# A change to a kernel

A Trainium2 kernel in raw Bass. Each change is traced through the code before it is run; then its result is given, and at the end why.

## The inputs

From the reference program:

~~~python
kernel_name = 'mk_dlrm_tower_d1_rec_r8_636a32'
~~~

The reference program's inputs, by name, type and shape:

~~~text
dense_ctx: float32 [512, 16]
ids: int32 [512, 27]
tbl_0: float32 [1250, 128]
tbl_1: float32 [12500, 128]
tbl_2: float32 [125000, 128]
tbl_3: float32 [1000, 128]
tbl_4: float32 [1000, 128]
tbl_5: float32 [1250, 128]
tbl_6: float32 [1250, 128]
tbl_7: float32 [1000, 128]
tbl_8: float32 [1000, 128]
tbl_9: float32 [1250, 128]
tbl_10: float32 [1250, 128]
tbl_11: float32 [12500, 128]
tbl_12: float32 [1000, 128]
tbl_13: float32 [1000, 128]
tbl_14: float32 [12500, 128]
tbl_15: float32 [12500, 128]
tbl_16: float32 [1000, 128]
tbl_17: float32 [1250, 128]
tbl_18: float32 [1250, 128]
tbl_19: float32 [1000, 128]
tbl_20: float32 [1000, 128]
tbl_21: float32 [1250, 128]
tbl_22: float32 [12500, 128]
tbl_23: float32 [1250, 128]
tbl_24: float32 [12500, 128]
tbl_25: float32 [1250, 128]
tbl_26: float32 [1000, 128]
W_top1: float32 [367, 512]
b_top1: float32 [512]
W_top2: float32 [512, 256]
b_top2: float32 [256]
W_top3: float32 [256, 1]
~~~

## The kernel

This version passes the check below. Lines that stand in the diff are not repeated here, as marked.

~~~python
from contextlib import ExitStack
import concourse.bass as bass
from concourse import mybir
F32 = mybir.dt.float32
F32R = mybir.dt.float32r
I32 = mybir.dt.int32
U32 = mybir.dt.uint32
ALU = mybir.AluOpType
ACT = mybir.ActivationFunctionType
P = 128
QUAD = 32
QUADS = P // QUAD
BANK = 512
TGROUP = 4
EXACT_ROWS = 4096
# ... lines 16 to 29 stand in the diff
def pair_place(lower, upper, features):
    low = low_columns(features)
    if upper > low:
        return (upper - low - 1) % QUADS, lower, (upper - low - 1) // QUADS
    return (upper - 1) // (TILES - 1), moved_row(features) + lower, (upper - 1) % (TILES - 1)
def moved_row(features):
    return features - 1 - QUADS
def slot_order(features):
    return list(PICKED) + [t for t in range(features) if t not in PICKED]
def dlrm_tower(nc, ids, ids_picked, dense, picked, gathered, w1, b1, w2, b2, w3, out):
    K = len(picked)
    F = K + len(gathered)
    CHUNKS = ids.shape[1]
    DROWS, B = dense.shape[1:]
    D = gathered[0].shape[1]
    H1 = w1.shape[2]
    H2 = w2.shape[2]
# ... lines 47 to 53 stand in the diff
    HOT = [sum(PER_ROW[:p]) for p in range(NSETS + 1)]
    MOST = max(PER_ROW)
    SET_OF = [p for p in range(NSETS) for _ in range(WIDTH[p])]
    BLOCKS = P // QUADS
# ... lines 58 to 64 stand in the diff
    PER_QUADRANT = TILES - 1
    MOVES = -(-LOW // PER_QUADRANT)
    assert 0 < LOW <= QUADS * PER_QUADRANT and MOVED + LOW <= QUAD and CHUNKS == ROWBUFS + 1 == 4
    assert w1.shape[1] == TILES
    LATE = F - QUADS
    EARLY_GROUPS = -(-(LATE - K) // TGROUP)
    GROUP_STARTS = [K + -(-(LATE - K) * q // EARLY_GROUPS) for q in range(EARLY_GROUPS + 1)] + [F]
    GROUPS = list(zip(GROUP_STARTS[:-1], GROUP_STARTS[1:]))
    NG = len(GROUPS)
# ... lines 74 to 81 stand in the diff
        def ps(name, shape):
            return ctx.enter_context(nc.psum_tensor(name, shape, F32))
        def sem(name):
# ... lines 85 to 90 stand in the diff
        w3_sb = sb("w3_sb", [P, OB2])
# ... lines 92 to 109 stand in the diff
        acc = ps("acc", [P, 4, BANK])
        wide = ps("wide", [P, 2, BANK])
        tp = ps("tp", [P, 2, TGROUP, P])
        s_ids = sem("s_ids")
        s_idsp = sem("s_idsp")
        s_w1 = sem("s_w1")
        s_w2 = sem("s_w2")
        s_small = sem("s_small")
        s_dense = sem("s_dense")
        s_y = sem("s_y")
        s_rownum = sem("s_rownum")
        s_table = [sem(f"s_table{i}") for i in range(TABLEBUFS)]
        s_gath = [[sem(f"s_gath{c}_{q}") for q in range(NG)] for c in range(CHUNKS)]
        s_zeroident = sem("s_zeroident")
        s_ident = sem("s_ident")
        s_cleared = sem("s_cleared")
        s_idsf = sem("s_idsf")
        s_chooser = sem("s_chooser")
        s_spread = sem("s_spread")
        s_wanted = sem("s_wanted")
        s_onehot = sem("s_onehot")
# ... lines 131 to 144 stand in the diff
        s_h1 = sem("s_h1")
        s_h1out = [sem(f"s_h1out{i}") for i in range(2)]
        s_h2 = sem("s_h2")
        s_h2out = [sem(f"s_h2out{i}") for i in range(2)]
        s_yacc = sem("s_yacc")
        s_yout = sem("s_yout")
        def h1_order(c):
            return (0, 1, 2, 3) if c % 2 == 0 else (2, 3, 0, 1)
        def h1_bank(o):
            return acc[:, o, 0:P]
        def h2_bank(c, o):
            return h1_bank(h1_order(c)[o])
        def y_bank(c):
            return h2_bank(c, 0)[0:1]
        def h1_done(c, o):
            return c * OB1 + h1_order(c).index(o) + 1
        def h1_left(c, o):
# ... lines 162 to 169 stand in the diff
            return c * P + s * BLOCKS + g
        def of_sample(c, s, g, a, b):
            return embT[:, sample(c, s, g):sample(c, s, g) + 1, a:b].rearrange("d o t -> d (o t)")
        def emb_out(copy, n):
            c, (a, b) = n // NG, GROUPS[n % NG]
            return copy(embT[:, c * P:(c + 1) * P, a:b], tp[:, n % 2, 0:b - a, :].rearrange("d t b -> d b t"))
        def end_out(copy, bank):
            a = LATE + HALF * bank
            return copy(embT[:, LASTC * P:(LASTC + 1) * P, a:a + HALF],
                        tp[:, bank, 0:HALF, :].rearrange("d t b -> d b t"))
        def columns_out(copy, c, h, s, rows_of, tiles):
            b0 = s * BLOCKS + h * REGION
            for j in range(QUADS):
                last = copy(pairs[QUAD * j:QUAD * j + rows_of.shape[0], c, tiles, b0:b0 + REGION],
# ... lines 184 to 205 stand in the diff
            def load_table(i):
                if i >= TABLEBUFS:
                    sp.wait_ge(s_low, i - TABLEBUFS + 1)
                k = PER_ROW[SET_OF[i]]
                rows_of = picked[i].rearrange("(p k) d -> p k d", k=k)
                cut = PR // 16 * 16
                for a, b in ((0, cut), (cut, PR)):
                    sp.dma_start(table[a:b, i % TABLEBUFS, 0:k, :], rows_of[a:b]).then_inc(s_table[i % TABLEBUFS], 16)
            sp.dma_start(idx[:, :, :], ids).then_inc(s_ids, 16)
            sp.dma_start(ids_int[:, :], ids_picked).then_inc(s_idsp, 16)
            for i in range(K):
                load_table(i)
            sp.dma_start(w3_sb[:, :], w3).then_inc(s_small, 16)
            sp.dma_start(b1_sb[:, :], b1).then_inc(s_small, 16)
            sp.dma_start(b2_sb[:, :], b2).then_inc(s_small, 16)
            sp.wait_ge(s_cleared, 1)
            for j in range(QUADS):
# ... lines 223 to 229 stand in the diff
                for j in range(MOVES):
                    u0, u1 = PER_QUADRANT * j, min(PER_QUADRANT * (j + 1), LOW)
                    at = QUAD * j + MOVED
                    sp.dma_start(pairs[at:at + u1, c, 0:u1 - u0, :],
                                 stage[0:u1, c % 2, u0:u1, :]).then_inc(s_moved[c % 2], 16)
            def store_y(c):
                sp.wait_ge(s_yout, c + 1)
# ... lines 237 to 252 stand in the diff
                                    base=0, pattern=[[-1, P]], channel_multiplier=1).then_inc(s_ident, 1)
            pool.wait_ge(s_ids, 16)
            for c in range(CHUNKS):
                if c == ROWBUFS:
                    pool.wait_ge(s_tp, NG)
                for q, (a, b) in enumerate(GROUPS):
                    for t in range(a - K, b - K):
                        pool.indirect_dma_start(
                            rows[:, c % ROWBUFS, t, :], None, gathered[t],
                            bass.IndirectOffsetOnAxis(ap=idx[:, c, t:t + 1].bitcast(U32), axis=0),
                        ).then_inc(s_gath[c][q], 16)
        @block.tensor
        def _(pe):
            def spread(p):
# ... lines 267 to 273 stand in the diff
                def times(part, t, k, start, stop):
                    return nc.tensor.matmul(acc[:, pick_bank(p, t), :], part[:, p % 2, t, k, :],
                                            onehot[:, (HOT[p] + k) % HOTBUFS, t, :], start=start, stop=stop)
                if p >= 2:
                    pe.wait_ge(s_pickout, p - 1)
                first = HIGHS_FIRST if p == 0 else 1
                for t in range(WIDTH[p]):
                    pe.wait_ge(s_high, FIRST[p] + t + 1)
                    for k in range(first):
                        if t == 0:
                            pe.wait_ge(s_onehot, HOT[p] + k + 1)
                        times(high, t, k, k == 0, False)
                for t in range(WIDTH[p]):
                    pe.wait_ge(s_low, FIRST[p] + t + 1)
                    for k in range(first):
                        last = times(low, t, k, False, False)
                        if t == WIDTH[p] - 1:
                            last.then_inc(s_used, 1)
                for k in range(first, PER_ROW[p]):
                    pe.wait_ge(s_onehot, HOT[p] + k + 1)
                    for t in range(WIDTH[p]):
# ... lines 295 to 319 stand in the diff
                if n >= 2:
                    pe.wait_ge(s_emb[n % 2], n // 2)
                for t in range(a, b):
                    last = nc.tensor.transpose(tp[:, n % 2, t - a, :], rows[:, c % ROWBUFS, t - K, :], ident[:, :])
                last.then_inc(s_tp, 1)
            def last_transposes():
                pe.wait_ge(s_gath[LASTC][NG - 1], 16 * (F - LATE))
                for t in range(LATE, F):
                    bank = (t - LATE) // HALF
                    if t == LATE + HALF * bank:
                        pe.wait_ge(s_emb[bank], (END + 1 - bank) // 2)
                    last = nc.tensor.transpose(tp[:, bank, (t - LATE) % HALF, :], rows[:, LASTC % ROWBUFS, t - K, :],
                                               ident[:, :])
                    if t == LATE + HALF * bank + HALF - 1:
# ... lines 334 to 347 stand in the diff
                for g in range(part * (REGION // 2), (part + 1) * (REGION // 2)):
                    for s in range(QUADS):
                        last = nc.tensor.matmul(products(h, columns)[QUAD * s:QUAD * s + columns, g, :],
                                                of_sample(c, s, h * REGION + g, 0, columns),
                                                of_sample(c, s, h * REGION + g, 1, columns + 1), start=True, stop=True)
                if part == 1:
                    last.then_inc(s_gram, 1)
            def late_gram(h, part):
                for e in range(2):
                    pe.wait_ge(s_embend[e], 1)
                    pe.wait_ge(s_pairs[e], REGIONS * LASTC + h + 1)
                for g in range(part * (REGION // 2), (part + 1) * (REGION // 2)):
                    for s in range(QUADS):
                        last = nc.tensor.matmul(products(h, F - LATE)[QUAD * s:QUAD * s + F - 1, g, :],
                                                of_sample(LASTC, s, h * REGION + g, 0, F - 1),
                                                of_sample(LASTC, s, h * REGION + g, LATE, F), start=True, stop=True)
                if part == 1:
                    last.then_inc(s_lategram, 1)
            def layer1_tiles(c, o, tiles):
                for r in tiles:
                    last = nc.tensor.matmul(h1_bank(o), w1_sb[:, r, o * P:(o + 1) * P], pairs[:, c, r, :],
                                            start=(r == 0), stop=(r == TILES - 1))
                if r == TILES - 1:
# ... lines 371 to 377 stand in the diff
                    pe.wait_ge(s_yout, c)
                elif o == before[1]:
                    pe.wait_ge(s_h2out[1], c)
                else:
                    pe.wait_ge(s_h1out[o % 2], h1_left(c - 1, o))
            def layer1(c, blocks):
                pe.wait_ge(s_moved[c % 2], moved_count(c))
# ... lines 385 to 390 stand in the diff
                    i = order[n]
                    pe.wait_ge(s_h1out[i % 2], h1_left(c, i))
                    for o in range(OB2):
                        if n == 0 and o == 1:
                            pe.wait_ge(s_h1out[order[1] % 2], h1_left(c, order[1]))
                        last = nc.tensor.matmul(h2_bank(c, o), w2_sb[:, i, o * P:(o + 1) * P],
                                                h1[:, c % 2, i, :], start=(n == 0), stop=(n == OB1 - 1))
                        if n == OB1 - 1:
                            last.then_inc(s_h2, 1)
            def layer3(c):
                for i in range(OB2):
                    pe.wait_ge(s_h2out[i], c + 1)
                    last = nc.tensor.matmul(y_bank(c), w3_sb[:, i:i + 1], h2[:, c % 2, i, :],
                                            start=(i == 0), stop=(i == OB2 - 1))
                last.then_inc(s_yacc, 1)
# ... lines 406 to 474 stand in the diff
            for e in range(2):
                pe.wait_ge(s_late[e], REGIONS)
            for o in h1_order(LASTC):
                layer1_tiles(LASTC, o, range(TILES - 1, TILES))
            layer2(LASTC)
            layer3(LASTC)
        @block.vector
        def _(dve):
            def one_hot(p, k):
                n = HOT[p] + k
# ... lines 485 to 491 stand in the diff
                k = PER_ROW[p]
                dve.wait_ge(s_high, i + 1)
                if p >= 2:
                    dve.wait_ge(s_used, HOT[p - 1])
                nc.vector.tensor_tensor(low[:, p % 2, t, 0:k, :], table[:, i % TABLEBUFS, 0:k, :],
                                        high[:, p % 2, t, 0:k, :].bitcast(F32), ALU.subtract).then_inc(s_low, 1)
            def transposed(n):
                dve.wait_ge(s_tp, n + 1)
                emb_out(nc.vector.tensor_copy, n).then_inc(s_emb[n % 2], 1)
            def gram_out(c, h):
# ... lines 502 to 508 stand in the diff
                        dve.wait_ge(s_h1, h1_done(c, o))
                        nc.vector.tensor_scalar(h1[:, c % 2, o, :], h1_bank(o), b1_sb[:, o:o + 1], 0.0,
                                                ALU.add, ALU.max).then_inc(s_h1out[0], 1)
            def h2_block(c):
                dve.wait_ge(s_h2, c * OB2 + 1)
                nc.vector.tensor_scalar(h2[:, c % 2, 0, :], h2_bank(c, 0), b2_sb[:, 0:1], 0.0,
                                        ALU.add, ALU.max).then_inc(s_h2out[0], 1)
            def y_row(c):
                dve.wait_ge(s_yacc, c + 1)
# ... lines 518 to 528 stand in the diff
                for k in range(hots_first):
                    one_hot(p, k)
                for t in range(WIDTH[p]):
                    split_low(FIRST[p] + t)
                for k in range(hots_first, PER_ROW[p]):
                    one_hot(p, k)
            dve.wait_ge(s_cleared, 1)
            dve.wait_ge(s_small, 48)
            gram_out(0, 0)
# ... lines 538 to 562 stand in the diff
            h1_blocks(LASTC, h1_order(LASTC))
            h2_block(LASTC)
            y_row(LASTC)
        @block.scalar
        def _(act):
            def split_high(i):
                p, t = SET_OF[i], i - FIRST[SET_OF[i]]
                k = PER_ROW[p]
                act.wait_ge(s_table[i % TABLEBUFS], 32 * (i // TABLEBUFS + 1))
                if p >= 2:
                    act.wait_ge(s_used, HOT[p - 1])
                nc.scalar.copy(high[:, p % 2, t, 0:k, :], table[:, i % TABLEBUFS, 0:k, :]).then_inc(s_high, 1)
            def wanted_out(p):
                act.wait_ge(s_spread, p + 1)
                if p >= 2:
                    act.wait_ge(s_onehot, HOT[p - 1])
                nc.scalar.copy(wanted[:, p % 2, 0:WIDTH[p], :], wide[0:PR, 0:WIDTH[p], :]).then_inc(s_wanted, 1)
            def picked_out(p):
                act.wait_ge(s_used, HOT[p + 1])
                bank = pick_bank(p, 0)
# ... lines 583 to 596 stand in the diff
            def gram_out(c, h):
# ... lines 598 to 604 stand in the diff
                        act.wait_ge(s_h1, h1_done(c, o))
                        nc.scalar.activation(h1[:, c % 2, o, :], h1_bank(o), ACT.Relu,
                                             bias=b1_sb[:, o:o + 1]).then_inc(s_h1out[1], 1)
            def h2_block(c):
                act.wait_ge(s_h2, c * OB2 + 2)
                nc.scalar.activation(h2[:, c % 2, 1, :], h2_bank(c, 1), ACT.Relu,
                                     bias=b2_sb[:, 1:2]).then_inc(s_h2out[1], 1)
            wanted_out(0)
            for t in range(WIDTH[0]):
                split_high(t)
            wanted_out(1)
# ... lines 616 to 652 stand in the diff
                act.wait_ge(s_lategram, h + 1)
                late_out(nc.scalar.copy, LASTC, h, (2, 3)).then_inc(s_late[1], 1)
            h1_blocks(LASTC, h1_order(LASTC))
            h2_block(LASTC)
def kernel(**inputs):
    import numpy as np
    import concourse.bacc as bacc
    from concourse.bass_utils import run_bass_kernel_spmd
    ids, dense, w1 = inputs["ids"], inputs["dense_ctx"], inputs["W_top1"]
    B, F = ids.shape
    h1 = w1.shape[1]
    drows = dense.shape[1] // QUADS
    order = slot_order(F)
    slot_of = {t: n for n, t in enumerate(order)}
    placed = np.zeros((QUADS, QUAD, TILES, h1), w1.dtype)
    pair = 0
    for t in range(F):
        for u in range(t + 1, F):
            lower, upper = sorted((slot_of[t], slot_of[u]))
            placed[pair_place(lower, upper, F)] = w1[pair]
            pair += 1
    placed[:, QUAD - drows:, TILES - 1] = w1[pair:].reshape(QUADS, drows, h1)
    K = len(PICKED)
    laid = {
        "ids": ids[:, order[K:]].reshape(B // P, P, F - K).transpose(1, 0, 2),
        "ids_picked": ids[:, order[:K]].T,
        "dense": dense.T.reshape(QUADS, drows, B),
        "w1": placed.reshape(P, TILES, h1),
        "b1": inputs["b_top1"].reshape(-1, P).T,
        "w2": inputs["W_top2"].reshape(h1 // P, P, -1).transpose(1, 0, 2),
        "b2": inputs["b_top2"].reshape(-1, P).T,
        "w3": inputs["W_top3"].reshape(-1, P).T,
    }
    for t in range(F):
        laid[f"tbl_{t}"] = inputs[f"tbl_{t}"]
    nc = bacc.Bacc("TRN2", target_bir_lowering=False, num_devices=1)
    arrays, ap = {}, {}
    for name, a in laid.items():
        a = np.ascontiguousarray(a)
        arrays[f"in_{name}_dram"] = a
        ap[name] = nc.dram_tensor(f"in_{name}_dram", a.shape, mybir.dt.from_np(a.dtype), kind="ExternalInput").ap()
    out = nc.dram_tensor("out_y_dram", (B // P, 1, P), F32, kind="ExternalOutput").ap()
    tables = [ap[f"tbl_{t}"] for t in order]
    dlrm_tower(nc, ap["ids"], ap["ids_picked"], ap["dense"], tables[:K], tables[K:],
               ap["w1"], ap["b1"], ap["w2"], ap["b2"], ap["w3"], out)
    r = run_bass_kernel_spmd(nc, [arrays], core_ids=[0])
    return r.results[0]["out_y_dram"].reshape(B, 1)
~~~

## The check

Each version is built for the chip and then run in the instruction-level simulator with its race detector on. The run must end, and the outputs must be finite and agree with the reference within bounds. A version can fail by a data race, a semaphore race, a deadlock, NaN or inf, wrong values, a read of memory that it has not written, or a refusal by the build. The simulator fills memory that was never written with NaN and refuses most reads of bytes that still belong to an earlier tile.

## Change 1, to the kernel above

~~~diff
--- before.py
+++ after.py
@@ -16,14 +16,14 @@
 ROWBUFS = 3
 WARMUP = 6
 WARM_AGAIN = 4
-TABLEBUFS = 4
-HOTBUFS = 10
+TABLEBUFS = 3
+HOTBUFS = 16
 HIGHS_FIRST = 4
 HOTS_FIRST = 2
 TILES = 4
 PAIR = 2
-SPLIT_LAST = True
-SETS = ((3, 4), (7, 8), (12, 13), (16, 19), (20, 26), (0,))
+HALVED = 2
+SETS = ((3, 4), (7, 8), (12, 13), (16, 19), (20, 26))
 PICKED = tuple(t for tables in SETS for t in tables)
 def low_columns(features):
     return features - 1 - QUADS * TILES
@@ -47,7 +47,7 @@
     OB1, OB2 = H1 // P, H2 // P
     PR = 125
     NSETS = len(SETS)
-    LASTSET = NSETS - 1
+    WHOLE = NSETS - HALVED
     WIDTH = [len(tables) for tables in SETS]
     FIRST = [sum(WIDTH[:p]) for p in range(NSETS)]
     PER_ROW = [picked[FIRST[p]].shape[0] // PR for p in range(NSETS)]
@@ -58,7 +58,7 @@
     REGION = 16
     REGIONS = BLOCKS // REGION
     assert D == P and B == CHUNKS * P == BANK and F <= QUAD - DROWS and OB1 == 4 and OB2 == 2
-    assert max(WIDTH) <= PAIR and PER_ROW[LASTSET] <= HOTBUFS
+    assert min(PER_ROW) == MOST and max(WIDTH) <= PAIR and HOT[NSETS] - HOT[WHOLE] <= HOTBUFS and HALVED == 2
     assert all(picked[i].shape[0] == PR * PER_ROW[SET_OF[i]] <= EXACT_ROWS for i in range(K))
     LOW = low_columns(F)
     MOVED = moved_row(F)
@@ -74,8 +74,8 @@
     END = CHUNKS * NG - 1
     LASTC = CHUNKS - 1
     HALF = (F - LATE) // 2
-    WHILE_PICKING = (1, 3, 5, 6, 8)
-    assert NG == 4 and LOW <= K and max(b - a for a, b in GROUPS) <= TGROUP and NSETS == 6
+    WHILE_PICKING = (1, 3, 5, 6, 7)
+    assert NG == 5 and LOW <= K and max(b - a for a, b in GROUPS) <= TGROUP and NSETS == 5
     with ExitStack() as ctx:
         def sb(name, shape, dt=F32, within=ctx):
             return within.enter_context(nc.sbuf_tensor(name, shape, dt))
@@ -85,6 +85,8 @@
             return ctx.enter_context(nc.semaphore(name))
         idx = sb("idx", [P, CHUNKS, F - K], I32)
         rows = sb("rows", [P, ROWBUFS, F - K, D])
+        with ExitStack() as loading:
+            ids_int = sb("ids_int", [K, B], I32, within=loading)
         embT = sb("embT", [P, B, F])
         pairs = sb("pairs", [P, CHUNKS, TILES, P])
         ident = sb("ident", [P, P])
@@ -92,18 +94,17 @@
         b1_sb = sb("b1_sb", [P, OB1])
         b2_sb = sb("b2_sb", [P, OB2])
         with ExitStack() as picking:
-            rownum = [sb(f"rownum{p}", [PR, PER_ROW[p]], within=picking) for p in (0, LASTSET)]
-            ids_int = sb("ids_int", [K, B], I32, within=picking)
+            table = sb("table", [PR, TABLEBUFS, MOST, D], within=picking)
             ids_f = sb("ids_f", [K, B], F32R, within=picking)
-            chooser = sb("chooser", [K, K, P], F32R, within=picking)
+            chooser = sb("chooser", [K, K], F32R, within=picking)
+            rownum = sb("rownum", [PR, MOST], within=picking)
             wanted = sb("wanted", [PR, 2, PAIR, B], within=picking)
-            table = sb("table", [PR, TABLEBUFS, MOST, D], within=picking)
             high = sb("high", [PR, 2, PAIR, MOST, D], F32R, within=picking)
             low = sb("low", [PR, 2, PAIR, MOST, D], F32R, within=picking)
             onehot = sb("onehot", [PR, HOTBUFS, PAIR, B], F32R, within=picking)
-        stage = sb("stage", [LOW, 2, LOW, P])
         w1_sb = sb("w1_sb", [P, TILES, H1])
         w2_sb = sb("w2_sb", [P, OB1, H2])
+        stage = sb("stage", [LOW, 2, LOW, P])
         h1 = sb("h1", [P, 2, OB1, P])
         h2 = sb("h2", [P, 2, OB2, P])
         y_sb = sb("y_sb", [1, B])
@@ -131,14 +132,15 @@
         s_high = sem("s_high")
         s_low = sem("s_low")
         s_used = sem("s_used")
-        s_lasthalf = sem("s_lasthalf")
+        s_half = sem("s_half")
         s_pickout = sem("s_pickout")
-        s_lastout = sem("s_lastout")
+        s_halfout = sem("s_halfout")
         s_tp = sem("s_tp")
         s_emb = [sem(f"s_emb{i}") for i in range(2)]
         s_embend = [sem(f"s_embend_{e}") for e in ("dve", "act")]
         s_gram = sem("s_gram")
         s_pairs = [sem(f"s_pairs_{e}") for e in ("dve", "act")]
+        s_stage = [sem(f"s_stage_{e}") for e in ("dve", "act")]
         s_lategram = sem("s_lategram")
         s_late = [sem(f"s_late_{e}") for e in ("dve", "act")]
         s_moved = [sem(f"s_moved{i}") for i in range(2)]
@@ -162,8 +164,10 @@
             return 2 * c + h1_order(c).index(o) // 2 + 1
         def moved_count(c):
             return 16 * MOVES * (c // 2 + 1)
-        def pick_bank(p, t, half=0):
-            return PAIR * ((p + half) % 2) + t
+        def pick_bank(p, t):
+            return PAIR * (p % 2) + t
+        def half_done(p, half):
+            return HALVED * half + p - WHOLE + 1
         def products(h, columns):
             return wide[:, h, 0:REGION * columns].rearrange("p (g n) -> p g n", g=REGION)
         def sample(c, s, g):
@@ -184,22 +188,25 @@
                             rows_of[:, :, j:j + QUADS * (tiles.stop - tiles.start - 1) + 1:QUADS]
                             .rearrange("p g r -> p r g"))
             return last
-        def pairs_out(copy, c, h, strips, tiles):
-            columns = LOW + QUADS * tiles
+        def stage_out(copy, c, h, s, columns):
+            b0 = s * BLOCKS + h * REGION
+            return copy(stage[:, c % 2, :, b0:b0 + REGION],
+                        products(h, columns)[QUAD * s:QUAD * s + LOW, :, 0:LOW].rearrange("p g r -> p r g"))
+        def pairs_out(copy, c, h, strips):
             for s in strips:
-                rows_of = products(h, columns)[QUAD * s:QUAD * s + columns]
-                columns_out(copy, c, h, s, rows_of[:, :, LOW:columns], slice(0, tiles))
-                b0 = s * BLOCKS + h * REGION
-                last = copy(stage[:, c % 2, :, b0:b0 + REGION],
-                            rows_of[0:LOW, :, 0:LOW].rearrange("p g r -> p r g"))
+                columns_out(copy, c, h, s, products(h, F - 1)[QUAD * s:QUAD * s + F - 1, :, LOW:F - 1], slice(0, TILES))
+                last = stage_out(copy, c, h, s, F - 1)
+            return last
+        def early_out(copy, h, strips):
+            for s in strips:
+                last = columns_out(copy, LASTC, h, s, products(h, LATE - 1)[QUAD * s:QUAD * s + LATE - 1, :, LOW:LATE - 1],
+                                   slice(0, TILES - 1))
             return last
         def late_out(copy, c, h, strips):
             for s in strips:
                 rows_of = products(h, F - LATE)[QUAD * s:QUAD * s + F - 1]
                 last = columns_out(copy, c, h, s, rows_of, slice(TILES - 1, TILES))
             return last
-        def tiles_at_once(c):
-            return TILES - 1 if SPLIT_LAST and c == LASTC else TILES
         block = ctx.enter_context(nc.Block())
         @block.sync
         def _(sp):
@@ -223,7 +230,7 @@
                 top = QUAD * (j + 1)
                 sp.dma_start(pairs[top - DROWS:top, :, TILES - 1, :],
                              dense[j].rearrange("d (c b) -> d c b", c=CHUNKS)).then_inc(s_dense, 16)
-            sp.wait_ge(s_lasthalf, 2)
+            sp.wait_ge(s_low, K)
             sp.dma_start(w1_sb[:, :, :], w1).then_inc(s_w1, 16)
             sp.dma_start(w2_sb[:, :, :], w2).then_inc(s_w2, 16)
             def move(c):
@@ -237,16 +244,18 @@
                 sp.dma_start(out[c], y_sb[0:1, c * P:(c + 1) * P]).then_inc(s_y, 16)
             for c in range(CHUNKS):
                 for e in range(2):
-                    sp.wait_ge(s_pairs[e], REGIONS * (c + 1))
+                    if c < LASTC:
+                        sp.wait_ge(s_pairs[e], REGIONS * (c + 1))
+                    else:
+                        sp.wait_ge(s_stage[e], 1)
                 move(c)
             for c in range(CHUNKS):
                 store_y(c)
             sp.wait_ge(s_y, 16 * CHUNKS)
         @block.gpsimd
         def _(pool):
-            for n, p in enumerate((0, LASTSET)):
-                nc.gpsimd.iota(rownum[n][:, :], base=0, pattern=[[1, PER_ROW[p]]], channel_multiplier=PER_ROW[p],
-                               allow_small_or_imprecise_dtypes=True).then_inc(s_rownum, 1)
+            nc.gpsimd.iota(rownum[:, :], base=0, pattern=[[1, MOST]], channel_multiplier=MOST,
+                           allow_small_or_imprecise_dtypes=True).then_inc(s_rownum, 1)
             nc.gpsimd.memset(ident[:, :], 0.0).then_inc(s_zeroident, 1)
             pool.wait_ge(s_zeroident, 1)
             nc.gpsimd.affine_select(out=ident[:, :], in_=ident[:, :], compare_op=ALU.not_equal, fill=1.0,
@@ -267,7 +276,7 @@
                 if p >= 1:
                     pe.wait_ge(s_wanted, p)
                 for t in range(WIDTH[p]):
-                    last = nc.tensor.matmul(wide[:, t, :], chooser[:, FIRST[p] + t, :], ids_f[:, :],
+                    last = nc.tensor.matmul(wide[:, t, :], chooser[:, FIRST[p] + t:FIRST[p] + t + 1].to_broadcast([K, P]), ids_f[:, :],
                                             start=True, stop=True)
                 last.then_inc(s_spread, 1)
             def pick(p):
@@ -295,25 +304,26 @@
                         times(high, t, k, False, False)
                         last = times(low, t, k, False, k == PER_ROW[p] - 1)
                     last.then_inc(s_used, 1)
-            def pick_last(half, k0, k1):
-                p = LASTSET
+            def pick_half(p, half, k0, k1):
                 cols = slice(half * (B // 2), (half + 1) * (B // 2))
-                if k0 == 0:
-                    pe.wait_ge(s_pickout, p - 1 + half)
+                if k0 == 0 and half == 0:
+                    pe.wait_ge(s_pickout, p - 1)
                     for t in range(WIDTH[p]):
                         pe.wait_ge(s_high, FIRST[p] + t + 1)
                         pe.wait_ge(s_low, FIRST[p] + t + 1)
+                if k0 == 0 and half == 1:
+                    pe.wait_ge(s_halfout, half_done(p, 0))
                 for k in range(k0, k1):
                     if half == 0:
                         pe.wait_ge(s_onehot, HOT[p] + k + 1)
                     for t in range(WIDTH[p]):
                         for part in (high, low):
-                            last = nc.tensor.matmul(acc[:, pick_bank(p, t, half), cols], part[:, p % 2, t, k, :],
+                            last = nc.tensor.matmul(acc[:, pick_bank(p, t), cols], part[:, p % 2, t, k, :],
                                                     onehot[:, (HOT[p] + k) % HOTBUFS, t, cols],
                                                     start=(k == 0 and part is high),
                                                     stop=(k == PER_ROW[p] - 1 and part is low))
                 if k1 == PER_ROW[p]:
-                    last.then_inc(s_lasthalf, 1)
+                    last.then_inc(s_half, 1)
             def transposes(n):
                 c, (a, b) = n // NG, GROUPS[n % NG]
                 pe.wait_ge(s_gath[c][n % NG], 16 * (b - a))
@@ -334,14 +344,12 @@
                         last.then_inc(s_tp, 1)
             def gram(c, h, part):
                 n = c * REGIONS + h
-                columns = LOW + QUADS * tiles_at_once(c)
-                last_group = NG * c + NG - 1
-                if tiles_at_once(c) < TILES:
-                    last_group -= 1
+                columns = F - 1 if c < LASTC else LATE - 1
+                groups = NG * (c + 1) if c < LASTC else END
                 if part == 0:
-                    pe.wait_ge(s_lastout, c // 2 + 1)
+                    pe.wait_ge(s_halfout, HALVED * (c // 2 + 1))
                     for bank in range(2):
-                        pe.wait_ge(s_emb[bank], (last_group + 2 - bank) // 2)
+                        pe.wait_ge(s_emb[bank], (groups + 1 - bank) // 2)
                     if n >= 2:
                         for e in range(2):
                             pe.wait_ge(s_pairs[e], n - 1)
@@ -371,7 +379,7 @@
                     last.then_inc(s_h1, 1)
             def bank_free(c, o):
                 if c == 0:
-                    pe.wait_ge(s_lastout, 2)
+                    pe.wait_ge(s_halfout, 2 * HALVED)
                     return
                 before = h1_order(c - 1)
                 if o == before[0]:
@@ -385,6 +393,11 @@
                 for o in blocks:
                     bank_free(c, o)
                     layer1_tiles(c, o, range(TILES))
+            def keep_busy(c, times):
+                o = h1_order(c)[0]
+                bank_free(c, o)
+                for _ in range(times):
+                    nc.tensor.matmul(h1_bank(o), ident[:, :], ident[:, :], start=True, stop=True)
             def layer2(c, steps=range(OB1)):
                 order = h1_order(c)
                 for n in steps:
@@ -406,69 +419,88 @@
             pe.wait_ge(s_ident, 1)
             for _ in range(WARMUP):
                 nc.tensor.matmul(acc[:, 0, 0:P], ident[:, :], ident[:, :], start=True, stop=True)
-            pe.wait_ge(s_chooser, K)
+            pe.wait_ge(s_chooser, 1)
             pe.wait_ge(s_idsf, 1)
             spread(0)
             for _ in range(WARM_AGAIN):
                 nc.tensor.matmul(acc[:, 0, 0:P], ident[:, :], ident[:, :], start=True, stop=True)
             spread(1)
             done = 0
-            for p in range(LASTSET):
+            for p in range(WHOLE):
                 if p >= 1:
                     spread(p + 1)
                 pick(p)
                 for n in range(done, WHILE_PICKING[p]):
                     transposes(n)
                 done = WHILE_PICKING[p]
-            last_rows = PER_ROW[LASTSET]
-            pick_last(0, 0, last_rows)
-            pick_last(1, 0, last_rows // 2)
+            spread(WHOLE + 1)
+            a, b = WHOLE, WHOLE + 1
+            pick_half(a, 0, 0, MOST)
+            transposes(5)
+            pick_half(b, 0, 0, MOST)
+            transposes(6)
+            pick_half(a, 1, 0, 2)
+            transposes(7)
+            pick_half(a, 1, 2, 4)
             gram(0, 0, 0)
-            pick_last(1, last_rows // 2, last_rows)
+            pick_half(a, 1, 4, 6)
             gram(0, 0, 1)
+            pick_half(a, 1, 6, MOST)
+            gram(0, 1, 0)
             transposes(8)
-            gram(0, 1, 0)
+            pick_half(b, 1, 0, 2)
             gram(0, 1, 1)
+            pick_half(b, 1, 2, 4)
             transposes(9)
             gram(1, 0, 0)
+            pick_half(b, 1, 4, 6)
             gram(1, 0, 1)
+            pick_half(b, 1, 6, MOST)
             gram(1, 1, 0)
+            transposes(10)
             gram(1, 1, 1)
-            transposes(10)
             pe.wait_ge(s_w1, 16)
             pe.wait_ge(s_small, 48)
             pe.wait_ge(s_dense, 16 * QUADS)
             layer1(0, h1_order(0))
             transposes(11)
             pe.wait_ge(s_w2, 16)
-            layer2(0, (0, 1))
+            layer2(0)
+            transposes(12)
+            layer3(0)
+            layer1(1, h1_order(1))
+            transposes(13)
+            transposes(14)
             gram(2, 0, 0)
-            layer2(0, (2, 3))
+            layer2(1, (0, 1))
             gram(2, 0, 1)
-            layer3(0)
-            layer1(1, h1_order(1)[0:2])
+            layer2(1, (2, 3))
             gram(2, 1, 0)
-            layer1(1, h1_order(1)[2:4])
+            layer3(1)
             gram(2, 1, 1)
-            layer2(1)
-            transposes(12)
-            layer3(1)
-            transposes(13)
+            transposes(15)
+            keep_busy(2, 8)
+            transposes(16)
+            keep_busy(2, 6)
+            transposes(17)
             layer1(2, h1_order(2))
-            transposes(14)
+            transposes(18)
             layer2(2, (0, 1))
             gram(3, 0, 0)
+            gram(3, 0, 1)
             layer2(2, (2, 3))
-            gram(3, 0, 1)
-            layer3(2)
             gram(3, 1, 0)
             gram(3, 1, 1)
             last_transposes()
+            layer3(2)
             late_gram(0, 0)
             late_gram(0, 1)
             late_gram(1, 0)
             late_gram(1, 1)
+            keep_busy(3, 6)
             pe.wait_ge(s_moved[LASTC % 2], moved_count(LASTC))
+            for e in range(2):
+                pe.wait_ge(s_pairs[e], REGIONS * CHUNKS)
             for o in h1_order(LASTC):
                 bank_free(LASTC, o)
                 layer1_tiles(LASTC, o, range(TILES - 1))
@@ -485,7 +517,7 @@
                 if n >= HOTBUFS:
                     dve.wait_ge(s_used, n - HOTBUFS + 1)
                 nc.vector.tensor_scalar(onehot[:, n % HOTBUFS, 0:WIDTH[p], :], wanted[:, p % 2, 0:WIDTH[p], :],
-                                        rownum[0 if PER_ROW[p] == PER_ROW[0] else 1][:, k:k + 1],
+                                        rownum[:, k:k + 1],
                                         None, ALU.is_equal).then_inc(s_onehot, 1)
             def split_low(i):
                 p, t = SET_OF[i], i - FIRST[SET_OF[i]]
@@ -502,7 +534,16 @@
                 dve.wait_ge(s_gram, c * REGIONS + h + 1)
                 if c >= 2 and h == 0:
                     dve.wait_ge(s_moved[c % 2], moved_count(c - 2))
-                pairs_out(nc.vector.tensor_copy, c, h, (0, 1), tiles_at_once(c)).then_inc(s_pairs[0], 1)
+                pairs_out(nc.vector.tensor_copy, c, h, (0, 1)).then_inc(s_pairs[0], 1)
+            def early_part(h):
+                dve.wait_ge(s_gram, LASTC * REGIONS + h + 1)
+                if h == 0:
+                    dve.wait_ge(s_moved[LASTC % 2], moved_count(LASTC - 2))
+                for s in (0, 1):
+                    last = stage_out(nc.vector.tensor_copy, LASTC, h, s, LATE - 1)
+                if h == REGIONS - 1:
+                    last.then_inc(s_stage[0], 1)
+                early_out(nc.vector.tensor_copy, h, (0, 1)).then_inc(s_pairs[0], 1)
             def h1_blocks(c, blocks):
                 for o in blocks:
                     if o % 2 == 0:
@@ -518,11 +559,10 @@
                 nc.vector.tensor_copy(y_sb[0:1, c * P:(c + 1) * P], y_bank(c)).then_inc(s_yout, 1)
             nc.vector.memset(pairs[:, :, :, :], 0.0).then_inc(s_cleared, 1)
             dve.wait_ge(s_ident, 1)
-            for t in range(K):
-                nc.vector.tensor_copy(chooser[:, t, :], ident[0:K, t:t + 1].to_broadcast([K, P])).then_inc(s_chooser, 1)
+            nc.vector.tensor_copy(chooser[:, :], ident[0:K, 0:K]).then_inc(s_chooser, 1)
             dve.wait_ge(s_idsp, 16)
             nc.vector.tensor_copy(ids_f[:, :], ids_int[:, :]).then_inc(s_idsf, 1)
-            dve.wait_ge(s_rownum, 2)
+            dve.wait_ge(s_rownum, 1)
             for p in range(NSETS):
                 dve.wait_ge(s_wanted, p + 1)
                 hots_first = HIGHS_FIRST if p == 0 else HOTS_FIRST
@@ -538,25 +578,27 @@
             transposed(8)
             gram_out(0, 1)
             gram_out(1, 0)
+            transposed(10)
             gram_out(1, 1)
-            transposed(10)
             h1_blocks(0, h1_order(0))
             h2_block(0)
-            gram_out(2, 0)
+            transposed(12)
             y_row(0)
             h1_blocks(1, h1_order(1))
+            transposed(14)
+            gram_out(2, 0)
+            h2_block(1)
             gram_out(2, 1)
-            h2_block(1)
-            transposed(12)
             y_row(1)
+            transposed(16)
             h1_blocks(2, h1_order(2))
-            transposed(14)
+            transposed(18)
+            early_part(0)
             h2_block(2)
-            gram_out(3, 0)
-            y_row(2)
-            gram_out(3, 1)
+            early_part(1)
             dve.wait_ge(s_tp, END + 1)
             end_out(nc.vector.tensor_copy, 0).then_inc(s_embend[0], 1)
+            y_row(2)
             for h in range(REGIONS):
                 dve.wait_ge(s_lategram, h + 1)
                 late_out(nc.vector.tensor_copy, LASTC, h, (0, 1)).then_inc(s_late[0], 1)
@@ -583,14 +625,13 @@
                 nc.scalar.copy(embT[:, :, FIRST[p]:FIRST[p] + WIDTH[p]],
                                acc[:, bank:bank + WIDTH[p], :].rearrange("d t b -> d b t"),
                                ).then_inc(s_pickout, 1)
-            def last_out(half):
-                p = LASTSET
-                act.wait_ge(s_lasthalf, half + 1)
+            def half_out(p, half):
+                act.wait_ge(s_half, half_done(p, half))
                 cols = slice(half * (B // 2), (half + 1) * (B // 2))
-                bank = pick_bank(p, 0, half)
+                bank = pick_bank(p, 0)
                 nc.scalar.copy(embT[:, cols, FIRST[p]:FIRST[p] + WIDTH[p]],
                                acc[:, bank:bank + WIDTH[p], cols].rearrange("d t b -> d b t"),
-                               ).then_inc(s_lastout, 1)
+                               ).then_inc(s_halfout, 1)
             def transposed(n):
                 act.wait_ge(s_tp, n + 1)
                 emb_out(nc.scalar.copy, n).then_inc(s_emb[n % 2], 1)
@@ -598,7 +639,16 @@
                 act.wait_ge(s_gram, c * REGIONS + h + 1)
                 if c >= 2 and h == 0:
                     act.wait_ge(s_moved[c % 2], moved_count(c - 2))
-                pairs_out(nc.scalar.copy, c, h, (2, 3), tiles_at_once(c)).then_inc(s_pairs[1], 1)
+                pairs_out(nc.scalar.copy, c, h, (2, 3)).then_inc(s_pairs[1], 1)
+            def early_part(h):
+                act.wait_ge(s_gram, LASTC * REGIONS + h + 1)
+                if h == 0:
+                    act.wait_ge(s_moved[LASTC % 2], moved_count(LASTC - 2))
+                for s in (2, 3):
+                    last = stage_out(nc.scalar.copy, LASTC, h, s, LATE - 1)
+                if h == REGIONS - 1:
+                    last.then_inc(s_stage[1], 1)
+                early_out(nc.scalar.copy, h, (2, 3)).then_inc(s_pairs[1], 1)
             def h1_blocks(c, blocks):
                 for o in blocks:
                     if o % 2 == 1:
@@ -616,37 +666,43 @@
             for t in range(WIDTH[1]):
                 split_high(FIRST[1] + t)
             done = 0
-            for p in range(LASTSET):
-                if p + 2 < NSETS:
-                    split_high(FIRST[p + 2])
-                    wanted_out(p + 2)
-                    for t in range(1, WIDTH[p + 2]):
-                        split_high(FIRST[p + 2] + t)
+            for p in range(WHOLE):
+                split_high(FIRST[p + 2])
+                wanted_out(p + 2)
+                for t in range(1, WIDTH[p + 2]):
+                    split_high(FIRST[p + 2] + t)
                 picked_out(p)
                 for n in range(done, WHILE_PICKING[p]):
                     transposed(n)
                 done = WHILE_PICKING[p]
-            last_out(0)
-            last_out(1)
+            half_out(WHOLE, 0)
+            transposed(5)
+            half_out(WHOLE + 1, 0)
+            transposed(6)
             act.wait_ge(s_cleared, 1)
             act.wait_ge(s_small, 48)
+            transposed(7)
+            half_out(WHOLE, 1)
             gram_out(0, 0)
             gram_out(0, 1)
+            half_out(WHOLE + 1, 1)
             transposed(9)
             gram_out(1, 0)
             gram_out(1, 1)
             h1_blocks(0, h1_order(0))
             transposed(11)
             h2_block(0)
+            h1_blocks(1, h1_order(1))
+            transposed(13)
             gram_out(2, 0)
-            h1_blocks(1, h1_order(1))
+            h2_block(1)
             gram_out(2, 1)
-            h2_block(1)
-            transposed(13)
+            transposed(15)
+            transposed(17)
             h1_blocks(2, h1_order(2))
+            early_part(0)
             h2_block(2)
-            gram_out(3, 0)
-            gram_out(3, 1)
+            early_part(1)
             act.wait_ge(s_tp, END + 2)
             end_out(nc.scalar.copy, 1).then_inc(s_embend[1], 1)
             for h in range(REGIONS):
~~~

### Trace

1. The diff, in order.
   - Constants: TABLEBUFS 4 to 3, HOTBUFS 10 to 16, HALVED = 2, five SETS (table 0 leaves the picked ones). WHOLE replaces LASTSET.
   - Asserts: NG == 5, NSETS == 5, WHILE_PICKING = (1, 3, 5, 6, 7).
   - SBUF: `ids_int` moves to a `loading` stack under `embT`; `table` goes first in `picking`; `chooser` becomes [K, K]; there is one `rownum`; `stage` comes after `w2_sb`.
   - Semaphores: s_half, s_halfout and s_stage. `half_done` is new and `pick_bank` loses its half.
   - Helpers: stage_out, pairs_out, early_out.
   - SP: waits s_low >= K before w1/w2, and s_stage before the last move.
   - Pool: one iota.
   - PE: broadcast stationary in spread, pick_half, new gram waits, keep_busy, and a new program order.
   - DVE: one chooser copy, early_part, new order.
   - ACT: half_out, early_part, new order.

2. Sizes. MOVED + LOW <= 32 gives 2F - 22 <= 32, so F <= 27, and index 26 in SETS gives F = 27. K = 10, LOW = 10, LATE = 23. EARLY_GROUPS = ceil(13/4) = 4 and GROUP_STARTS = 10, 14, 17, 20, 23, 27, so NG = 5 as asserted. LASTC = 3, END = 19. HOTBUFS = 16 bounds two sets to MOST <= 8, and the calls up to `pick_half(b, 1, 6, MOST)` need more than 6 rows; 8 is taken. WHOLE = 3, so a = 3 and b = 4.

3. SBUF in bytes per partition.
   - Outside picking: idx 272, rows 26112, embT 55296, pairs 8192, ident 512, small weights 32. That makes 90416.
   - Picking: table 12288, ids_f 2048, chooser 40, rownum 32, wanted 8192, high 16384, low 16384, onehot 65536. That makes 120904.
   - The sum is 211320. The Trainium skill, in the SBUF page, gives about 208 KiB usable, 212992. It fits with about 1,500 to spare, enough for small alignment padding.

4. Do the overlays race? w1_sb plus w2_sb is 8192 + 4096 = 12288, exactly `table`. SP waits `s_low` at K = 10, and split_low waits s_high, so both readers of table have finished. `stage` covers ids_f, chooser, rownum and most of wanted. Its writers wait s_gram, and PE issues gram only after pick_half(4, 0) saw s_onehot = 40, so those readers are done. h1 lies over high and is written after s_h1, behind every pick. ids_int under embT: DVE reads it before s_idsf, and picked_out(0) comes after s_used = 8, which PE issues after that wait. These close.

5. Is `chooser[:, i:i+1].to_broadcast([K, P])` sound? It names the same values as the old chooser's row of copies, written by one DVE copy that spread waits for at s_chooser 1. The Trainium skill states no rule against a zero step in a stationary operand; nothing printed shows a fault.

6. Hot slots and tables. Sets 3 and 4 use n = 24 to 39, slots 8 to 15 then 0 to 7, all distinct. one_hot(39) waits s_used >= 24, which pick(2) reaches. load_table(3) waits s_low 1 and load_table(9) waits 7; split_low(6) waits s_used = HOT[2] = 16. No cycle here.

7. PE and ACT through the whole sets. PE runs pick(0), transposes(0), spread(2), pick(1), transposes 1 and 2, spread(3), pick(2), transposes 3 and 4, spread(4). transposes(4) waits s_emb[0] >= 2, met by transposed 0 and 2. ACT at p = 2 waits s_used 24 and then s_spread 5, which PE reaches without transposed 3. It proceeds.

8. First halves. pick_half(3, 0) waits s_pickout 2 and uses banks 2 and 3; pick_half(4, 0) waits s_pickout 3 and uses banks 0 and 1. s_half becomes 1, then 2. ACT runs half_out(3, 0), transposed(5), half_out(4, 0), transposed(6), transposed(7). transposes(7) waits s_emb[1] >= 3, met by 1, 3, 5. pick_half(3, 1) waits s_halfout 1, so PE does not write a bank that ACT is reading.

9. gram(0, 0, 0): s_halfout >= 2; groups = 5, so s_emb[0] >= 3 and s_emb[1] >= 2. Met. pick_half(3, 1, 6, 8) makes s_half 3. ACT passes half_out(3, 1), since half_done(3, 1) = 2 + 1 = 3. gram(0, 1, 0), transposes(8), pick_half(4, 1, 0, 2), gram(0, 1, 1), pick_half(4, 1, 2, 4) and transposes(9) follow. transposes(9) waits s_emb[1] >= 4, met by transposed(7). s_tp is 10.

10. Next on PE is `gram(1, 0, 0)`. Can its waits be met? For c = 1, groups = 5 * 2 = 10. Bank 0 needs (10 + 1) // 2 = 5, met by n = 0, 2, 4, 6 on ACT and 8 on DVE. Bank 1 needs (10 + 1 - 1) // 2 = 5, which are n = 1, 3, 5, 7 and 9. Only ACT's `transposed(9)` gives the fifth.

11. Where is transposed(9)? ACT's order after half_out(3, 1) is `gram_out(0, 0)`, `gram_out(0, 1)`, `half_out(WHOLE + 1, 1)`, `transposed(9)`. The half_out waits `act.wait_ge(s_half, half_done(p, half))`, and half_done(4, 1) = 2 * 1 + 4 - 3 + 1 = 4.

12. Who makes s_half 4? `if k1 == PER_ROW[p]: last.then_inc(s_half, 1)` fires for b's second half only in `pick_half(b, 1, 6, MOST)`. On PE that line stands after gram(1, 0, 0), pick_half(b, 1, 4, 6) and gram(1, 0, 1). Earlier increments were a/0, b/0 and a/1: three. So PE waits s_emb[1] = 5 while holding 4, and ACT waits s_half = 4 while holding 3.

13. Could another engine break it? DVE's program takes only even n (8, 10, 12, ...), and `s_emb[n % 2]` for these is s_emb[0]. DVE itself stops in gram_out(1, 0), on s_gram 3. The Trainium skill's PSUM page has ACT's queue as strict FIFO, and the wait stands ahead of transposed(9) in ACT's own stream, so transposed(9) cannot pass it.

14. Remaining places, briefly. The last chunk has LATE - 1 = 22 columns = 10 + 12, three tiles. early_part writes stage before s_stage, and the last move waits for it. s_pairs reaches 8 before the last layer 1 starts. These look consistent but lie beyond the stop.

15. Weighing: the overlays and halved banks close, with the tight space sum fitting. The cycle between PE at gram(1, 0, 0) and ACT at half_out(4, 1) is independent of timing and comes before any output. The forecast is a deadlock.

Verdict before the run: it deadlocks (chance of passing: 3 in 100).

### Result

The version deadlocked.

~~~text
DeadlockException: Deadlock detected!
simulate(): machine quiescent with 29 timeline(s) still parked — deadlock:
  core 0 I-1769: parked on SemWait { wait: SyncWait { sync_type: semaphore, id: 150, ant_name: Some("s_gram"), wait_mode: sem_ge_imm, wait_value: Some(3), wait_reg: None }, receive_overhead_ns: 7 }
  core 0 I-1992: parked on SemWait { wait: SyncWait { sync_type: semaphore, id: 142, ant_name: Some("s_half"), wait_mode: sem_ge_imm, wait_value: Some(4), wait_reg: None }, receive_overhead_ns: 8 }
[cut]
~~~

## Trying a fix

Steps 10 to 13 found this fault. I-1992, parked on s_half for 4, fits ACT in half_out(4, 1); I-1769, on s_gram for 3, fits DVE in gram_out(1, 0). The cut part hides PE's wait. A repair must put transposed(9) ahead of that half_out, leaving PE's order alone.

~~~diff
--- before.py
+++ after.py
@@ -686,6 +686,6 @@
             gram_out(0, 0)
             gram_out(0, 1)
+            transposed(9)
             half_out(WHOLE + 1, 1)
-            transposed(9)
             gram_out(1, 0)
             gram_out(1, 1)
~~~

PE issues transposes(9) before gram(1, 0, 0), so ACT can give the fifth s_emb[1]. PE then reaches pick_half(b, 1, 6, MOST), s_half becomes 4, and s_halfout becomes 4 before layer1(0). The later counts close: gram(3, 0, 0) needs 10 and 9 from s_emb, and the last transposes need the same. No space or increment count changes. A race or a slip in left-out lines could still show, but the printed orders hold. Chance of passing: 88 in 100.

The patched version passed the check.

The run confirms that the swap cures the cycle and that nothing it hid fails the check; the patched version was not run on a chip. "A repair must put transposed(9) ahead of that half_out" is too strong: on PE, `pick_half(b, 1, 4, 6)` and `pick_half(b, 1, 6, MOST)`, both placed in that order before `gram(1, 0, 0)`, would also break the cycle. The second alone would let `half_out(4, 1)` start before the matmuls of rows 4 and 5. The patch gives up only the last half's copy standing ahead of `transposed(9)`; the change stays whole.

## Why change 1 failed

The deciding rule is from the code: a wait in an engine's program holds what stands behind it, so a producer placed behind the wait cannot help to meet it.

Before the change PE issued all of `pick_last` before `gram(0, 0, 1)`, and so before any gram of chunk 1. ACT's `last_out(1)` could therefore always pass and let `transposed(9)` run.

A chip would hang too; the Trainium skill's page on debugging hangs names an unsatisfiable set of semaphore waits as a usual cause.

The trace in hindsight. The forecast was right, and steps 10 to 12 decided it; step 13 also placed DVE. The sums of step 3 come to 90416, 120904 and 211320 on recounting. The pass of the patched version shows that the tight space fits, and that in the simulator the overlays of step 4, the broadcast stationary left half open in step 5 and the last chunk of step 14 do not fail; it is no proof of these last three on the chip. The deadlock finding did not rest on left-out lines.

To carry over. When work is interleaved anew across engines' programs, check for each wait that its producer on another engine does not itself stand behind a wait that leads, directly or through further engines, to something later in this engine's own order. Compute the counts at each stop, here `s_emb[1]` against `s_half`.
